# A change to a kernel

A Trainium2 kernel in raw Bass. Each change is traced through the code before it is run; then its result is given, and at the end why.

## The inputs

From the reference program:

~~~python
kernel_name = 'mk_decoder_postln_d1_seqx_r8_9449c5'
~~~

The reference program's inputs, by name, type and shape:

~~~text
x: float32 [32, 64, 128]
ctx_1024: float32 [32, 64, 128]
mask_BxS2_bf1: bool [32, 64]
L0_attn_beta: float32 [16]
L0_attn_Wq: float32 [128, 128]
L0_attn_bq: float32 [128]
L0_attn_Wk: float32 [128, 128]
L0_attn_bk: float32 [128]
L0_attn_Wv: float32 [128, 128]
L0_attn_bv: float32 [128]
L0_attn_Wo: float32 [128, 128]
L0_attn_bo: float32 [128]
L0_xattn_W_q: float32 [128, 128]
L0_xattn_W_kv: float32 [128, 256]
L0_xattn_W_c: float32 [128, 128]
L0_ffn_w_gate: float32 [128, 8]
L0_ffn_c_fc: float32 [8, 128, 384]
L0_ffn_c_proj: float32 [8, 192, 128]
~~~

## The kernel

This version passes the check below. Parts that the changes do not touch are left out, as marked.

~~~python
from contextlib import ExitStack
import numpy as np
import concourse.bass as bass
from concourse import mybir
ALU = mybir.AluOpType
ACT = mybir.ActivationFunctionType
AX = mybir.AxisListType
F32 = mybir.dt.float32
BF16 = mybir.dt.bfloat16
U32 = mybir.dt.uint32
U8 = mybir.dt.uint8
S, B, C = 32, 64, 128
N = S * B
H, D = 16, 8
T = 128
NT = N // T
CT = 4
CH = CT * T
NC = N // CH
G = 4
I = H // G
V9 = D + 1
E, K2, CAP = 8, 2, 512
F = 192
FR = F - 128
ROW = C + 2
RB = 8
EPS = 1e-5
POOL_HEADS, ACT_HEADS, DMA_HEADS = range(0, 8), range(8, 12), range(12, H)
YS = 6
PAIR = [i ^ 1 for i in range(32)]
UNUSED = 1e6
K_ID, K_TRI, K_CAUSAL = 0, 128, 256
K_COSQ, K_SINQ, K_COSK, K_SINK = 288, 352, 416, 480
K_RANK, K_BASE, K_COEF, K_HEAD = 544, 552, 560, 564
K_COLS = K_HEAD + H
# ... lines 37 to 65 left out
def decoder_layer(nc, xT_d, ctxT_d, mask_d, cols_d, bv_d, w1_d, w2_d, wg_d, fc_d, proj_d, const_d, dest_d, blank_d, out):
    with ExitStack() as ctx:
        def sb(name, shape, dt=F32):
            return ctx.enter_context(nc.sbuf_tensor(name, shape, dt))
        def sem(name):
            return ctx.enter_context(nc.semaphore(name))
        slots_d = nc.dram_tensor("slots_d", (E * CAP, ROW), F32, kind="Internal").ap()
        picks_d = nc.dram_tensor("picks_d", (K2 * N, C), F32, kind="Internal").ap()
# ... lines 74 to 103 left out
        O = [sb(f"O{i}", [128, G, I, D]) for i in range(2)]
        OT = [sb(f"OT{i}", [128, T]) for i in range(2 * CT)]
# ... lines 106 to 112 left out
        xlin, ebuf, lbuf, wbuf = ([soft[:, 2 * n + i, :] for i in range(2)] for n in range(4))
# ... lines 114 to 123 left out
        SC = [soft[:, 4 + 2 * i:6 + 2 * i, :].rearrange("p a (h b) -> p (a h) b", b=B) for i in range(2)]
        PT = [work[:, 2 * i:2 * i + 2, :].rearrange("p a (h k s) -> p (a h) k s", k=2, s=S) for i in range(2)]
# ... lines 126 to 147 left out
        Y = [wide[i][:, 0:4, :].rearrange("p a (t c) -> p (a t) c", c=C) for i in range(2)]
        Z = wide[0][:, 4:8, :].rearrange("p a (t c) -> p (a t) c", c=C)
        R = wide[1][:, 4:8, :].rearrange("p a (t c) -> p (a t) c", c=C)
        PS = [ctx.enter_context(nc.psum_tensor(f"PS{i}", [128, 512], F32)) for i in range(3)]
        PSS = [ctx.enter_context(nc.psum_tensor(f"PSS{i}", [128, 2, 512], F32)) for i in range(2)]
        PS7 = ctx.enter_context(nc.psum_tensor("PS7", [128, 512], F32))
        ld_x = [sem(f"ld_x{c}") for c in range(NC)]
        ld_w1, ld_cst, ld_cols, ld_bv = sem("ld_w1"), sem("ld_cst"), sem("ld_cols"), sem("ld_bv")
        ld_ctx, ld_w2, ld_mask, ld_dest = sem("ld_ctx"), sem("ld_w2"), sem("ld_mask"), sem("ld_dest")
        ld_wg, ld_fc, ld_pj, ld_blank = sem("ld_wg"), sem("ld_fc"), sem("ld_pj"), sem("ld_blank")
        z_wide = [sem(f"z_wide{i}") for i in range(2)]
        z_small, z_cos, z_vb, z_vb1 = sem("z_small"), sem("z_cos"), sem("z_vb"), sem("z_vb1")
        init_d = sem("init_d")
        widened = [sem(f"widened{i}") for i in range(2)]
        wide_pool, wide_act = sem("wide_pool"), sem("wide_act")
        w_ready, t_ready = sem("w_ready"), sem("t_ready")
        rope_cos, rope_sin = sem("rope_cos"), sem("rope_sin")
        act_chain, dve_chain, pool_chain = sem("act_chain"), sem("dve_chain"), sem("pool_chain")
        sc_ready, xb_ready = sem("sc_ready"), sem("xb_ready")
        tabs_ready, rows_ready, ones_ready = sem("tabs_ready"), sem("rows_ready"), sem("ones_ready")
        pe_qk, pe_v1, pe_s1, pe_pv, pe_out, pe_t1 = (sem(n) for n in ("pe_qk", "pe_v1", "pe_s1", "pe_pv", "pe_out", "pe_t1"))
        sp_abs, sp_lin, sp_exp, sp_ln, sp_done = (sem(n) for n in ("sp_abs", "sp_lin", "sp_exp", "sp_ln", "sp_done"))
        p1_ready, v1_ready = sem("p1_ready"), sem("v1_ready")
        o_norm, o_ready = sem("o_norm"), sem("o_ready")
        mv_ready, r0_ready, normed = sem("mv_ready"), sem("r0_ready"), sem("normed")
        x1T_ready = sem("x1T_ready")
        pe_rope, rope_mul, rope_done = sem("pe_rope"), sem("rope_mul"), sem("rope_done")
        pe_v2, v2_ready, pe_s2, sub_done, exp_done, pt_ready = (
            sem(n) for n in ("pe_v2", "v2_ready", "pe_s2", "sub_done", "exp_done", "pt_ready"))
        pe_t2, x2T_ready, pe_gate, gate_sub, gate_exp, mem_ready, pe_cum, slot_ready = (
            sem(n) for n in ("pe_t2", "x2T_ready", "pe_gate", "gate_sub", "gate_exp", "mem_ready", "pe_cum", "slot_ready"))
        scattered = sem("scattered")
        et_in = [sem(f"et_in{e}") for e in range(E)]
        pe_te, xeT_ready, pe_h, sil_ready, hid_ready, pe_y, ys_ready = (
# ... lines 182 to 188 left out
        ROPES = [(w, c) for c in range(NC) for w in "kq"]
        def out_psum(t):
            return (PSS[1][:, 0, :] if t < NT else PS[0])[:, (t % CT) * 128:(t % CT) * 128 + 128]
# ... lines 192 to 205 left out
        def widen_wait(eng, u):
            if u < NC:
                eng.wait_ge(sp_done, 2 * u + 1)
            else:
                eng.wait_ge(rope_done, ROPES.index(("k", u - NC)) + 1)
# ... lines 211 to 216 left out
        def widen_pool(pool, u):
            widen_wait(pool, u)
            for h in POOL_HEADS:
                ins = pool.tensor_scalar(wide[u % 2][:, h, :], narrow(u)[:, :], col(K_HEAD + h), 0.0, ALU.mult, ALU.add)
            ins.then_inc(wide_pool, 1)
        def widen_act(act, u):
            widen_wait(act, u)
            for h in ACT_HEADS:
                ins = act.activation(wide[u % 2][:, h, :], narrow(u)[:, :], ACT.Copy, scale=col(K_HEAD + h))
            ins.then_inc(wide_act, 1)
        def weigh(act, e):
            act.wait_ge(pe_y, e + 1)
            if e >= YS:
                act.wait_ge(picked[e - YS], 16 * CT)
            for j in range(CT):
                act.activation(ys[e % YS][:, j, :], PS7[:, j * C:(j + 1) * C], ACT.Copy,
                               scale=et[e][:, j, C + 1:C + 2]).then_inc(ys_ready, 1)
        def expert_psum(e):
            if e % 2:
                return PSS[1][:, 0, :], PSS[1][:, 1, :], PS[1][:, :]
            return PSS[0][:, 0, :], PSS[0][:, 1, :], PS[2][:, :]
        def rope_products(dve, n):
            w, c = ROPES[n]
            dve.wait_ge(pe_rope, n + 1)
            if n == 1:
                dve.wait_ge(tabs_ready, 2)
            if n >= 2:
                dve.wait_ge(rope_done, n - 1)
            if w == "k":
                cos = cst[:, None, K_COSK:K_COSK + B].to_broadcast([128, CH // B, B])
                sin = cst[:, None, K_SINK:K_SINK + B].to_broadcast([128, CH // B, B])
            else:
                cos, sin = (tab[:, c * CH:(c + 1) * CH].rearrange("p (s b) -> p s b", b=B) for tab in (cosq, sinq))
            v = lambda ap: ap[:, :].rearrange("p (s b) -> p s b", b=B)
            dve.stream_shuffle(rb[n % 2][:, :], PS[1][:, :], PAIR).then_inc(rope_cos, 1)
            dve.tensor_tensor(v(ra[n % 2]), v(PS[1]), cos, ALU.mult).then_inc(rope_mul, 1)
            dve.wait_ge(rope_cos, n + 1)
            dve.tensor_tensor(v(rb[n % 2]), v(rb[n % 2]), sin, ALU.mult).then_inc(rope_sin, 1)
        block = ctx.enter_context(nc.Block())
        @block.sync
        def _(sp):
            sp.dma_start(w1[:, :, :], w1_d.rearrange("p (a n) -> p a n", a=4)).then_inc(ld_w1, 16)
            for c in range(NC):
                sp.dma_start(xT[:, c * CH:(c + 1) * CH], xT_d[:, c * CH:(c + 1) * CH]).then_inc(ld_x[c], 16)
            sp.dma_start(ctxT[:, :], ctxT_d).then_inc(ld_ctx, 16)
            sp.dma_start(w2[:, :, :], w2_d.rearrange("p (a n) -> p a n", a=4)).then_inc(ld_w2, 16)
            def widen(u):
                widen_wait(sp, u)
                if u < 2:
                    sp.wait_ge(z_wide[u], 1)
                for h in DMA_HEADS:
                    sp.dma_start(wide[u % 2][D * h:D * h + D, h, :], narrow(u)[D * h:D * h + D, :]).then_inc(widened[u % 2], 16)
            for u in range(2 * NC):
                widen(u)
                if u == 0:
                    sp.dma_start(fc[:, :, :], fc_d.rearrange("p (e f) -> p e f", e=E)).then_inc(ld_fc, 16)
                    sp.dma_start(pj0[:, :, :], proj_d[:, 0:128, :].rearrange("e p n -> p e n")).then_inc(ld_pj, 16)
                    sp.wait_ge(z_small, 1)
                    sp.dma_start(pj1[64:128, :, :], proj_d[:, 128:F, :].rearrange("e p n -> p e n")).then_inc(ld_pj, 16)
                    sp.dma_start(wg[:, :], wg_d).then_inc(ld_wg, 16)
            sp.wait_ge(scattered, 16 * NT * K2)
            for e in range(E):
                sp.dma_start(et[e][:, :, :], slots_d[e * CAP:(e + 1) * CAP, :].rearrange("(p j) n -> p j n", j=CT)).then_inc(et_in[e], 16)
            for e in range(E):
                sp.wait_ge(picked[e], 16 * CT)
            for c in range(NC):
                for k in range(K2):
                    sp.dma_start(Y[k][:, c * CT:(c + 1) * CT, :],
                                 picks_d[k * N + c * CH:k * N + (c + 1) * CH, :].rearrange("(t p) n -> p t n", p=T)).then_inc(y_in[c], 16)
            out_v = out.rearrange("s b n -> (s b) n").rearrange("(t p) n -> p t n", p=T)
            for c in range(NC):
                sp.wait_ge(normed, 2 * NT + CT * (c + 1))
                sp.dma_start(out_v[:, c * CT:(c + 1) * CT, :], R[:, c * CT:(c + 1) * CT, :]).then_inc(stored, 16)
            sp.wait_ge(stored, 16 * NC)
        @block.gpsimd
        def _(pool):
            chain = [0]
            def link(ins):
                chain[0] += 1
                ins.then_inc(pool_chain, 1)
                pool.wait_ge(pool_chain, chain[0])
            first, last = DMA_HEADS[0], DMA_HEADS[-1] + 1
            pool.memset(wide[0][:, first:last, :], 0.0).then_inc(z_wide[0], 1)
            pool.memset(wide[1][:, first:last, :], 0.0).then_inc(z_wide[1], 1)
            pool.memset(pj1[:, :, :], 0.0).then_inc(z_small, 1)
            pool.memset(zero_sb[:, :], 0.0).then_inc(z_cos, 1)
            pool.wait_ge(ld_cst, 16)
            def softplus_rest(c):
                for r in range(2):
                    n = 2 * c + r
                    pool.wait_ge(sp_exp, n + 1)
                    if c:
                        pool.wait_ge(sp_done, n - 1)
                    pool.tensor_scalar(wbuf[r][:, :], ebuf[r][:, :], 1.0, -1.0, ALU.add, ALU.add).then_inc(w_ready, 1)
                    pool.wait_ge(w_ready, n + 1)
                    pool.tensor_tensor(wbuf[r][:, :], ebuf[r][:, :], wbuf[r][:, :], ALU.subtract).then_inc(t_ready, 1)
            softplus_rest(0)
            widen_pool(pool, 0)
            pool.wait_ge(ld_cols, 16)
            for c in range(NC):
                pool.wait_ge(ld_x[c], 16)
            pool.tensor_scalar(xb[:, :], xT[:, :], cols[:, 3:4], 1.0, ALU.add, ALU.mult).then_inc(xb_ready, 1)
            softplus_rest(1)
            widen_pool(pool, 1)
            pool.wait_ge(ld_mask, 16)
            link(pool.tensor_scalar(maskf[:, :], mask8[:, :], 1.0, 0.0, ALU.mult, ALU.add))
            pool.tensor_scalar(mrow[:, :], maskf[:, :], col(K_COEF), 0.0, ALU.mult, ALU.add).then_inc(rows_ready, 1)
            pool.tensor_scalar(nrow[:, :], maskf[:, :], col(K_COEF + 2), col(K_COEF + 1), ALU.mult, ALU.add).then_inc(rows_ready, 1)
            softplus_rest(2)
            widen_pool(pool, 2)
            pool.wait_ge(init_d, 16 * 2 * E)
            m3 = maskf[:, :].rearrange("p (s b) -> p s b", b=B)
            for tab, k in ((cosq, K_COSQ), (sinq, K_SINQ)):
                pool.tensor_tensor(tab[:, :].rearrange("p (s b) -> p s b", b=B), m3,
                                   cst[:, None, k:k + B].to_broadcast([128, S, B]), ALU.mult).then_inc(tabs_ready, 1)
            softplus_rest(3)
            widen_pool(pool, 3)
            def rope_sum(n):
# ... lines 335 to 342 left out
                dst = kT2[c % 2] if w == "k" else qT2[c % 2]
                pool.tensor_tensor(dst[:, :], ra[n % 2][:, :], rb[n % 2][:, :], ALU.add).then_inc(rope_done, 1)
            for n, (w, c) in enumerate(ROPES):
                rope_sum(n)
# ... lines 347 to 356 left out
            for c in range(NC):
                pool.wait_ge(y_in[c], 32)
                pool.tensor_tensor(Z[:, c * CT:(c + 1) * CT, :], Y[0][:, c * CT:(c + 1) * CT, :], Y[1][:, c * CT:(c + 1) * CT, :], ALU.add).then_inc(y_sum, 1)
        @block.scalar
        def _(act):
            chain = [0]
            def link(ins):
                chain[0] += 1
                ins.then_inc(act_chain, 1)
                act.wait_ge(act_chain, chain[0])
# ... lines 367 to 379 left out
            def softplus(c, r):
                n = 2 * c + r
                act.wait_ge(pe_qk, n + 1)
                if c:
                    act.wait_ge(sp_done, n - 1)
                act.activation(ebuf[r][:, :], PS[r][:, :], ACT.Abs, scale=scol[:, 0:1], bias=scol[:, 1 + r:2 + r]).then_inc(sp_abs, 1)
                act.activation(xlin[r][:, :], PS[r][:, :], ACT.Identity, scale=scol[:, 0:1], bias=scol[:, 1 + r:2 + r]).then_inc(sp_lin, 1)
                act.wait_ge(sp_abs, n + 1)
                act.activation(ebuf[r][:, :], ebuf[r][:, :], ACT.Exp, scale=-1.0).then_inc(sp_exp, 1)
                act.wait_ge(sp_exp, n + 1)
                act.activation(lbuf[r][:, :], ebuf[r][:, :], ACT.Ln, bias=1.0).then_inc(sp_ln, 1)
            def v1_copy(t):
                c, i = divmod(t, CT)
                act.wait_ge(pe_v1, c + 1)
                if t == 0:
                    act.wait_ge(z_vb1, 2)
                if t >= 2:
                    act.wait_ge(pe_pv, t - 1)
                for g in range(G):
                    ps = slice(32 * g, 32 * g + 32)
                    ins = act.copy(Vb1[t % 2][ps, :, g, 0:D], PS[2][ps, i * C:(i + 1) * C].rearrange("p (h d) -> p h d", d=D))
                ins.then_inc(v1_ready, 1)
            def norm_start(c):
                a, b = c * CT, (c + 1) * CT
                act.wait_ge(mv_ready, b)
                act.wait_ge(ld_cst, 16)
                link(act.activation(lnv[:, a:b], mv[:, a:b, 1], ACT.Ln, bias=col(K_COEF + 3)))
                act.activation(r0[:, a:b], lnv[:, a:b], ACT.Exp, scale=-0.5).then_inc(r0_ready, 1)
            def x1T_copy(c):
                act.wait_ge(pe_t1, CT * (c + 1))
                dst = x1T[:, :].rearrange("p (s b) -> p b s", b=B)[:, c * 4 * CT:(c + 1) * 4 * CT, :]
                act.copy(dst, PSS[1][:, 1, :].rearrange("p (b s) -> p b s", s=S)).then_inc(x1T_ready, 1)
            softplus(0, 0)
            softplus(0, 1)
            act.wait_ge(ld_cst, 16)
            widen_act(act, 0)
            act.wait_ge(ld_blank, 16)
            act.wait_ge(z_cos, 1)
            for k in range(NT + 8):
                if k < NT:
                    v1_copy(k)
                if k < CT:
                    for e in range(2 * k, 2 * k + 2):
                        rows = slice(e * CAP, (e + 1) * CAP)
                        act.dma_start(slots_d[rows, :].rearrange("(p j) n -> p (j n)", j=4), blank_sb[:, :]).then_inc(init_d, 16)
                        act.dma_start(picks_d[rows, :].rearrange("(p j) n -> p (j n)", j=4), zero_sb[:, :]).then_inc(init_d, 16)
                if k % CT == 0 and k // CT + 1 < NC:
                    softplus(k // CT + 1, 0)
                if k % CT == 1 and k // CT + 1 < NC:
                    softplus(k // CT + 1, 1)
                if k % CT == 2 and k // CT + 1 < NC:
                    widen_act(act, k // CT + 1)
                if k >= 5 and (k - 5) % CT == 0 and (k - 5) // CT < NC:
                    norm_start((k - 5) // CT)
                if k == NT + 1:
                    widen_act(act, NC)
                if k >= 7 and (k - 7) % CT == 0 and (k - 7) // CT < NC:
                    x1T_copy((k - 7) // CT)
            def v2_copy(t):
                c, i = divmod(t, CT)
                act.wait_ge(pe_v2, c + 1)
                if t == 0:
                    act.wait_ge(z_vb, 2)
                if t >= 2:
                    act.wait_ge(pe_pv, NT + t - 1)
                for g in range(G):
                    for k in range(2):
                        src = 32 * (2 * (g // 2) + k)
                        ins = act.copy(Vb2[t % 2][32 * g:32 * g + 32, k, :, g, 0:D],
                                       PS[2][src:src + 32, i * C:(i + 1) * C].rearrange("p (h d) -> p h d", d=D))
                ins.then_inc(v2_ready, 1)
            def exp2(t):
                act.wait_ge(sub_done, t + 1)
                act.activation(SC[t % 2][:, :, :], SC[t % 2][:, :, :], ACT.Exp).then_inc(exp_done, 1)
            def x2T_copy(c):
                act.wait_ge(pe_t2, c + 1)
                if c:
                    act.wait_ge(pe_gate, c)
                act.copy(x2T[:, :], PS[0][:, :]).then_inc(x2T_ready, 1)
            def gate_exp_step(c):
                act.wait_ge(gate_sub, c + 1)
                act.activation(ge[:, :, :], gl[:, :, :], ACT.Exp).then_inc(gate_exp, 1)
            for k in range(NT + 8):
                if k >= 10 and (k - 10) % CT == 0 and (k - 10) // CT < NC:
                    x2T_copy((k - 10) // CT)
                if k < NT:
                    exp2(k)
                    v2_copy(k)
                if k >= 11 and (k - 11) % CT == 0 and (k - 11) // CT < NC:
                    gate_exp_step((k - 11) // CT)
                if k >= 8 and (k - 8) % CT == 0 and (k - 8) // CT < NC:
                    norm_start(NC + (k - 8) // CT)
                if k % CT == 2 and k // CT + 1 < NC:
                    widen_act(act, NC + k // CT + 1)
            for e in range(E):
                act.wait_ge(pe_te, e + 1)
                if e >= 2:
                    act.wait_ge(pe_h, e - 1)
                act.copy(xeT[e % 2][:, :], PS[0][:, :]).then_inc(xeT_ready, 1)
                act.wait_ge(pe_h, e + 1)
                if e >= 2:
                    act.wait_ge(hid_ready, e - 1)
                pa, pm = expert_psum(e)[0], expert_psum(e)[2]
                act.activation(sil[e % 2][:, 0, :], pa, ACT.Silu)
                act.activation(sil[e % 2][64:128, 1, :], pm[0:64, :], ACT.Silu).then_inc(sil_ready, 1)
                if e:
                    weigh(act, e - 1)
            weigh(act, E - 1)
            act.preload_act_table_set("natural_log_exp_and_others")
            for c in range(NC):
                norm_start(2 * NC + c)
        @block.tensor
        def _(pe):
            def project1(c):
                pe.wait_ge(ld_x[c], 16)
                if c == 0:
                    pe.wait_ge(ld_w1, 16)
                for r in range(2):
                    if c:
                        pe.wait_ge(sp_lin, 2 * c - 1 + r)
                    pe.matmul(PS[r][:, :], w1[:, r, :], xT[:, c * CH:(c + 1) * CH], start=True, stop=True).then_inc(pe_qk, 1)
            def project_v1(c):
                if c == 0:
                    pe.wait_ge(ld_bv, 16)
                    pe.wait_ge(ld_cst, 16)
                else:
                    pe.wait_ge(v1_ready, CT * c)
                for i in range(CT):
                    t = c * CT + i
                    pe.matmul(PS[2][:, i * C:(i + 1) * C], ident, bvb[:, :], start=True, stop=False)
                    ins = pe.matmul(PS[2][:, i * C:(i + 1) * C], xT[:, t * T:(t + 1) * T], w1[:, 2, :], start=False, stop=True)
                ins.then_inc(pe_v1, 1)
            def scores1(t):
                c, i = divmod(t, CT)
                if i == 0:
                    pe.wait_ge(sp_done, 2 * c + 2)
                    pe.wait_ge(widened[c % 2], widened_dma(c))
                    pe.wait_ge(wide_pool, c + 1)
                    pe.wait_ge(wide_act, c + 1)
                if t >= 2:
                    pe.wait_ge(p1_ready, t - 1)
                for j in range(G):
                    a = i * T + j * S
                    ins = pe.matmul(PSS[0][32 * j:32 * j + 32, t % 2, :], kT[c % 2][:, a:a + S], wide[c % 2][:, :, a:a + S],
                                    start=True, stop=True)
                ins.then_inc(pe_s1, 1)
            def values1(t):
                pe.wait_ge(p1_ready, t + 1)
                pe.wait_ge(v1_ready, t + 1)
                if t:
                    pe.wait_ge(o_norm, t)
                for i in range(I):
                    for g in range(G):
                        h = I * g + i
                        ins = pe.matmul(pv_psum[32 * g:32 * g + 32, i * G * V9:(i + 1) * G * V9],
                                        P1[t % 2][:, h, :], Vb1[t % 2][:, h, :, :].rearrange("p g v -> p (g v)"), start=True, stop=True)
                ins.then_inc(pe_pv, 1)
# ... lines 537 to 542 left out
            def bank1_free():
                pe.wait_ge(rope_mul, issued["rope"])
                pe.wait_ge(rope_cos, issued["rope"])
                if issued["gate"]:
                    pe.wait_ge(gate_sub, issued["gate"])
                if issued["count"]:
                    pe.wait_ge(slot_ready, issued["count"])
            def project_out(cc):
                layer, c = divmod(cc, NC)
                pe.wait_ge(o_ready, CT * (cc + 1))
                if cc == 0:
                    pe.wait_ge(xb_ready, 1)
                    pe.wait_ge(ld_cst, 16)
                if layer:
                    bank0_free()
                    issued["out"] += 1
                elif c:
                    pe.wait_ge(normed, CT * c)
                res = x1T if layer else xb
                for t in range(cc * CT, (cc + 1) * CT):
                    i = t - layer * NT
                    pe.matmul(out_psum(t), OT[t % (2 * CT)][:, :], w2[:, 3, :] if layer else w1[:, 3, :], start=True, stop=False)
                    ins = pe.matmul(out_psum(t), res[:, i * T:(i + 1) * T], ident, start=False, stop=True)
                ins.then_inc(pe_out, 1)
            def turn1(c):
                if c:
                    pe.wait_ge(x1T_ready, c)
                for i in range(CT):
                    pe.wait_ge(normed, c * CT + i + 1)
                    pe.transpose(PSS[1][:, 1, i * T:(i + 1) * T], x1n[c % 2][:, i, :], ident).then_inc(pe_t1, 1)
            def rope(n):
                w, c = ROPES[n]
                if n == 0:
                    pe.wait_ge(ld_w2, 16)
                    pe.wait_ge(ld_ctx, 16)
                    pe.wait_ge(sp_lin, 2 * NC)
                else:
                    bank1_free()
                issued["rope"] += 1
                if n == 1:
                    pe.wait_ge(x1T_ready, NC)
                src = (ctxT if w == "k" else x1T)[:, c * CH:(c + 1) * CH]
                pe.matmul(PS[1][:, :], w2[:, 1 if w == "k" else 0, :], src, start=True, stop=True).then_inc(pe_rope, 1)
            def values2_in(c):
                if c == 0:
                    pe.wait_ge(v1_ready, NT)
                else:
                    pe.wait_ge(v2_ready, CT * c)
                for i in range(CT):
                    t = c * CT + i
                    ins = pe.matmul(PS[2][:, i * C:(i + 1) * C], ctxT[:, t * T:(t + 1) * T], w2[:, 2, :], start=True, stop=True)
                ins.then_inc(pe_v2, 1)
            def scores2(t):
# ... lines 596 to 618 left out
                ins.then_inc(pe_s2, 1)
            def values2(t):
                pe.wait_ge(pt_ready, t + 1)
                pe.wait_ge(v2_ready, t + 1)
                if t:
                    pe.wait_ge(o_norm, NT + t)
                for i in range(I):
                    for k in range(2):
                        for g in range(G):
                            h = I * g + i
                            ins = pe.matmul(pv_psum[32 * g:32 * g + 32, i * G * V9:(i + 1) * G * V9], PT[t % 2][:, h, k, :],
                                            Vb2[t % 2][:, k, h, :, :].rearrange("p g v -> p (g v)"), start=(k == 0), stop=(k == 1))
                ins.then_inc(pe_pv, 1)
            def turn2(c):
                bank0_free()
                issued["turn"] += 1
                for i in range(CT):
                    t = c * CT + i
                    pe.wait_ge(normed, NT + t + 1)
                    ins = pe.transpose(PS[0][:, i * T:(i + 1) * T], xrow[:, t, 0, 0:C], ident)
                ins.then_inc(pe_t2, 1)
            def gate(c):
                if c == 0:
                    pe.wait_ge(ld_wg, 16)
                bank1_free()
                issued["gate"] += 1
                pe.wait_ge(x2T_ready, c + 1)
                for i in range(CT):
                    ins = pe.matmul(gate_psum[:, i * E:(i + 1) * E], x2T[:, i * T:(i + 1) * T], wg[:, :], start=True, stop=True)
                ins.then_inc(pe_gate, 1)
            def count(c):
                pe.wait_ge(mem_ready, c + 1)
                bank1_free()
                issued["count"] += 1
                if c == 0:
                    pe.wait_ge(ones_ready, 2)
                pe.matmul(cum_psum, tri[:, :], mem[:, :, :].rearrange("p t e -> p (t e)"), start=True, stop=True)
                for j in range(CT):
                    m = CT - j
                    ins = pe.matmul(cum_psum[:, (j + 1) * E:], ones[:, :], mem[:, j:j + 1, :].to_broadcast([128, m, E]),
                                    start=False, stop=True, skip_group_check=True)
                ins.then_inc(pe_cum, 1)
            project1(0)
            for k in range(NT + 8):
                if k % CT == 0 and k < NT:
                    project_v1(k // CT)
                if k % CT == 0 and k // CT + 1 < NC:
                    project1(k // CT + 1)
                if k < NT:
                    scores1(k)
                if 1 <= k <= NT:
                    values1(k - 1)
                if k >= 5 and (k - 5) % CT == 0 and (k - 5) // CT < NC:
                    project_out((k - 5) // CT)
                if k == NT - 2:
                    rope(0)
                if k >= 7 and (k - 7) % CT == 0 and (k - 7) // CT < NC:
                    turn1((k - 7) // CT)
            rope(1)
            for k in range(NT + 9):
                if k < NT:
                    scores2(k)
                if k < NT and k % CT == 0:
                    values2_in(k // CT)
                if k % CT == 1 and k // CT + 1 < NC:
                    rope(2 * (k // CT + 1))
                if k % CT == 3 and k // CT + 1 < NC:
                    rope(2 * (k // CT + 1) + 1)
                if k >= 10 and (k - 10) % CT == 0 and (k - 10) // CT < NC:
                    turn2((k - 10) // CT)
                if 2 <= k <= NT + 1:
                    values2(k - 2)
                for off, step in ((12, count), (10, gate), (7, lambda c: project_out(NC + c))):
                    if k >= off and (k - off) % CT == 0 and (k - off) // CT < NC:
                        step((k - off) // CT)
            def turn_rows(e):
                pe.wait_ge(et_in[e], 16)
                if e:
                    pe.wait_ge(xeT_ready, e)
                for j in range(CT):
                    ins = pe.transpose(PS[0][:, j * T:(j + 1) * T], et[e][:, j, 0:C], ident)
                ins.then_inc(pe_te, 1)
            def hidden(e):
                if e == 0:
                    pe.wait_ge(ld_fc, 16)
                pe.wait_ge(xeT_ready, e + 1)
                if e >= 2:
                    pe.wait_ge(hid_ready, e - 1)
                pa, pg, pm = expert_psum(e)
                x = xeT[e % 2][:, :]
                pe.matmul(pa, fc[:, e, 0:128], x, start=True, stop=True)
                pe.matmul(pg, fc[:, e, 128:256], x, start=True, stop=True)
                pe.matmul(pm[0:64, :], fc[:, e, 256:320], x, start=True, stop=True)
                pe.matmul(pm[64:128, :], fc[:, e, 320:384], x, start=True, stop=True).then_inc(pe_h, 1)
            def expert_out(e):
                if e == 0:
                    pe.wait_ge(ld_pj, 32)
                else:
                    pe.wait_ge(ys_ready, CT * e)
                pe.wait_ge(hid_ready, e + 1)
                for j in range(CT):
                    o = PS7[:, j * C:(j + 1) * C]
                    pe.matmul(o, hid[e % 2][:, 0, j * T:(j + 1) * T], pj0[:, e, :], start=True, stop=False)
                    ins = pe.matmul(o, hid[e % 2][:, 1, j * T:(j + 1) * T], pj1[:, e, :], start=False, stop=True)
                ins.then_inc(pe_y, 1)
            turn_rows(0)
            for e in range(E):
                hidden(e)
                if e + 1 < E:
                    turn_rows(e + 1)
                expert_out(e)
        @block.vector
        def _(dve):
            chain = [0]
            def link(ins):
                chain[0] += 1
                ins.then_inc(dve_chain, 1)
                dve.wait_ge(dve_chain, chain[0])
            for i in range(2):
# ... lines 738 to 741 left out
            def softplus(c, r):
                n = 2 * c + r
                dve.wait_ge(sp_ln, n + 1)
                dve.wait_ge(sp_lin, n + 1)
                link(dve.scalar_tensor_tensor(xlin[r][:, :], xlin[r][:, :], 0.0, lbuf[r][:, :], ALU.max, ALU.add))
                if c >= 2 and r == 0:
                    dve.wait_ge(widened[c % 2], widened_dma(c - 2))
                    dve.wait_ge(wide_pool, c - 1)
                    dve.wait_ge(wide_act, c - 1)
                if c >= 2 and r == 1:
                    dve.wait_ge(pe_s1, CT * (c - 1))
                dve.wait_ge(t_ready, n + 1)
                dst = (qT if r == 0 else kT)[c % 2]
                dve.tensor_tensor(dst[:, :], xlin[r][:, :], wbuf[r][:, :], ALU.add).then_inc(sp_done, 1)
            def causal(t):
                dve.wait_ge(pe_s1, t + 1)
                if t == 0:
                    dve.wait_ge(ld_cst, 16)
                if t >= 2:
                    dve.wait_ge(pe_pv, t - 1)
                dve.tensor_tensor(P1[t % 2][:, :, :], PSS[0][:, t % 2, :].rearrange("p (h s) -> p h s", s=S),
                                  cst[:, None, K_CAUSAL:K_CAUSAL + S].to_broadcast([128, H, S]), ALU.mult).then_inc(p1_ready, 1)
            def attn_out(t):
                dve.wait_ge(pe_pv, t + 1)
                pv = pv_psum.rearrange("p (i g v) -> p i g v", i=I, g=G)
                link(dve.reciprocal(rden[:, t % 2, :, :], pv[:, :, :, D]))
                dve.tensor_tensor(O[t % 2][:, :, :, :].rearrange("p g i d -> p i g d"), pv[:, :, :, 0:D],
                                  rden[:, t % 2, :, :, None].to_broadcast([128, I, G, D]), ALU.mult).then_inc(o_norm, 1)
                dve.wait_ge(o_norm, t + 1)
                if t >= 2 * CT:
                    dve.wait_ge(pe_out, t // CT - 1)
                dve.transpose(OT[t % (2 * CT)][:, :], O[t % 2][:, :, :, :].rearrange("p g i d -> p (g i d)")).then_inc(o_ready, 1)
            def moments(c, src):
# ... lines 775 to 777 left out
                for t in range(c * CT, (c + 1) * CT):
                    dve.bn_aggr(mv[:, t, :], stats[:, t, :]).then_inc(mv_ready, 1)
            def moments_out(c):
                dve.wait_ge(pe_out, c + 1)
                moments(c, out_psum)
            def norm(c, src, dst):
                a, b = c * CT, (c + 1) * CT
                dve.wait_ge(r0_ready, c + 1)
                link(dve.tensor_tensor(r1[:, a:b], r0[:, a:b], r0[:, a:b], ALU.mult))
                link(dve.scalar_tensor_tensor(r1[:, a:b], mv[:, a:b, 1], EPS, r1[:, a:b], ALU.add, ALU.mult))
                link(dve.tensor_scalar(r1[:, a:b], r1[:, a:b], -0.5, 1.5, ALU.mult, ALU.add))
                link(dve.tensor_tensor(rstd[:, a:b], r1[:, a:b], r0[:, a:b], ALU.mult))
                for t in range(a, b):
                    d, s = dst(t), src(t)
                    dve.tensor_scalar(d, s, mv[:, t, 0:1], rstd[:, t:t + 1], ALU.subtract, ALU.mult).then_inc(normed, 1)
            def norm1(c):
                if c >= 2:
                    dve.wait_ge(pe_t1, CT * (c - 1))
                norm(c, out_psum, lambda t: x1n[c % 2][:, t % CT, :])
            def norm2(c):
                norm(NC + c, lambda t: out_psum(t)[:, None, :].to_broadcast([128, K2, C]), lambda t: xrow[:, t - NT, :, 0:C])
            softplus(0, 0)
            softplus(0, 1)
            for k in range(NT + 7):
                if k < NT:
                    causal(k)
                if 1 <= k <= NT:
                    attn_out(k - 1)
                if k >= 5 and (k - 5) % CT == 0 and (k - 5) // CT < NC:
                    moments_out((k - 5) // CT)
                if k % CT == 1 and k // CT + 1 < NC:
                    softplus(k // CT + 1, 0)
                if k % CT == 2 and k // CT + 1 < NC:
                    softplus(k // CT + 1, 1)
                if k == 2:
                    dve.memset(ones[:, :], 1.0).then_inc(ones_ready, 1)
                    dve.tensor_copy(tri[:, :], cst[:, K_TRI:K_TRI + 128]).then_inc(ones_ready, 1)
                    dve.memset(carry[0][:, :], 0.0)
                    dve.memset(mem[:, :, :], 0.0)
                    for i in range(2):
                        link(dve.memset(Vb2[i][:, :, :, :, :].rearrange("p k h g v -> p (k h g v)"), 0.0))
                        for g in range(G):
                            ins = dve.memset(Vb2[i][32 * g:32 * g + 32, :, :, g, D:V9], 1.0)
                        ins.then_inc(z_vb, 1)
                if k >= 6 and (k - 6) % CT == 0 and (k - 6) // CT < NC:
                    norm1((k - 6) // CT)
                if k == NT:
                    rope_products(dve, 0)
            def maxsub(t):
                dve.wait_ge(pe_s2, t + 1)
                link(dve.tensor_reduce(mx2[:, t % 2, :], PSS[t % 2][:, :, :].rearrange("p a (h b) -> p (a h) b", b=B), AX.X, ALU.max))
                if t >= 2:
                    dve.wait_ge(pt_ready, t - 1)
                dve.tensor_tensor(SC[t % 2][:, :, :], PSS[t % 2][:, :, :].rearrange("p a (h b) -> p (a h) b", b=B),
                                  mx2[:, t % 2, :, None].to_broadcast([128, H, B]), ALU.subtract).then_inc(sub_done, 1)
            def turn_probs(t):
                dve.wait_ge(exp_done, t + 1)
                if t >= 2:
                    dve.wait_ge(pe_pv, NT + t - 1)
                dve.transpose(PT[t % 2][:, :, :, :].rearrange("p h k s -> p (h k s)"), SC[t % 2][:, :, :].rearrange("p h b -> p (h b)")).then_inc(pt_ready, 1)
            def route_a(c):
                dve.wait_ge(pe_gate, c + 1)
                p = gate_psum.rearrange("p (t e) -> p t e", e=E)
                link(dve.tensor_reduce(g1[:, :], p, AX.X, ALU.max))
                dve.tensor_tensor(gl[:, :, :], p, g1[:, :, None].to_broadcast([128, CT, E]), ALU.subtract).then_inc(gate_sub, 1)
            def route_b(c):
                dve.wait_ge(gate_exp, c + 1)
                link(dve.tensor_reduce(g1[:, :], ge[:, :, :], AX.X, ALU.add))
# ... lines 846 to 856 left out
                if c:
                    dve.wait_ge(pe_cum, c)
                dve.tensor_tensor(mem[:, 0:CT, :], pick[:, 0, :, :], pick[:, 1, :, :], ALU.add).then_inc(mem_ready, 1)
                dve.tensor_copy(xrow[:, c * CT:(c + 1) * CT, :, C + 1].rearrange("p t k -> p k t"), gm[:, :, :])
            def route_c(c):
                dve.wait_ge(pe_cum, c + 1)
                cum = cum_psum.rearrange("p (t e) -> p t e", e=E)
                link(dve.tensor_tensor(pos[:, :, :], cum[:, 0:CT, :], carry[c % 2][:, None, :].to_broadcast([128, CT, E]), ALU.add))
                dve.tensor_tensor(carry[(c + 1) % 2][:, :], cum[:, CT, :], carry[c % 2][:, :], ALU.add)
                for k in range(K2):
                    link(dve.tensor_tensor(pp[:, k, :, :], pos[:, :, :], pick[:, k, :, :], ALU.mult))
                    link(dve.tensor_tensor(pq[:, k, :, :], pick[:, k, :, :], cst[:, None, K_BASE:K_BASE + E].to_broadcast([128, CT, E]), ALU.mult))
                link(dve.tensor_reduce(psel[:, :, :], pp[:, :, :, :], AX.X, ALU.add))
                link(dve.tensor_reduce(bsel[:, :, :], pq[:, :, :, :], AX.X, ALU.add))
                link(dve.tensor_scalar(over[:, :, :], psel[:, :, :], float(CAP), UNUSED, ALU.is_ge, ALU.mult))
                link(dve.tensor_tensor(psel[:, :, :], psel[:, :, :], bsel[:, :, :], ALU.add))
                dve.tensor_tensor(slot[:, c * CT:(c + 1) * CT, :].rearrange("p t k -> p k t"), psel[:, :, :], over[:, :, :], ALU.add).then_inc(slot_ready, 1)
            rope_products(dve, 1)
            dve.wait_ge(ld_dest, 16)
            dve.tensor_copy(xrow[:, :, :, C].bitcast(U32), dest[:, :, :])
            for k in range(NT + 10):
                for off, step in ((11, route_a), (12, route_b)):
                    if k >= off and (k - off) % CT == 0 and (k - off) // CT < NC:
                        step((k - off) // CT)
                if k < NT:
                    maxsub(k)
                if 3 <= k <= NT + 2:
                    attn_out(NT + k - 3)
                if 1 <= k <= NT:
                    turn_probs(k - 1)
                if k % CT == 1 and k // CT + 1 < NC:
                    rope_products(dve, 2 * (k // CT + 1))
                if k % CT == 3 and k // CT + 1 < NC:
                    rope_products(dve, 2 * (k // CT + 1) + 1)
                for off, step in ((8, lambda c: moments_out(NC + c)), (9, norm2), (13, route_c)):
                    if k >= off and (k - off) % CT == 0 and (k - off) // CT < NC:
                        step((k - off) // CT)
            dve.wait_ge(pe_pv, 2 * NT)
            for i in range(2):
                link(dve.memset(hid[i][0:64, 1, :], 0.0))
            for e in range(E):
                pa, pg, pm = expert_psum(e)
                dve.wait_ge(sil_ready, e + 1)
                if e >= 2:
                    dve.wait_ge(pe_y, e - 1)
                dve.tensor_tensor(hid[e % 2][:, 0, :], sil[e % 2][:, 0, :], pg, ALU.mult)
                dve.tensor_tensor(hid[e % 2][64:128, 1, :], sil[e % 2][64:128, 1, :], pm[64:128, :], ALU.mult).then_inc(hid_ready, 1)
            for c in range(NC + 1):
                if c < NC:
                    dve.wait_ge(y_sum, c + 1)
                    a, b = c * CT, (c + 1) * CT
                    link(dve.tensor_tensor(Z[:, a:b, :], Z[:, a:b, :], xrow[:, a:b, 0, 0:C], ALU.add))
                    moments(2 * NC + c, lambda t: Z[:, t - 2 * NT, :])
                if c:
                    norm(2 * NC + c - 1, lambda t: Z[:, t - 2 * NT, :], lambda t: R[:, t - 2 * NT, :])
# ... lines 912 to 931 left out
def kernel(**inputs):
# ... lines 933 to 936 left out
    for name, a in _lay_out(inputs).items():
        a = np.ascontiguousarray(a)
        arrays[f"in_{name}"] = a
        args.append(nc.dram_tensor(f"in_{name}", a.shape, mybir.dt.from_np(a.dtype), kind="ExternalInput").ap())
    out = nc.dram_tensor("out_0", (S, B, C), F32, kind="ExternalOutput").ap()
# ... lines 942 to 945 left out
~~~

## The check

Each version is built for the chip and then run in the instruction-level simulator with its race detector on. The run must end, and the outputs must be finite and agree with the reference within bounds. A version can fail by a data race, a semaphore race, a deadlock, NaN or inf, wrong values, a read of memory that it has not written, or a refusal by the build. The simulator fills memory that was never written with NaN and refuses most reads of bytes that still belong to an earlier tile. The race detector takes semaphore waits and drains, with what follows from them, as order. Queue order serves between TensorE's matmuls and transposes, except in the row-tile case below; on another engine it does not order a compute instruction's write after an earlier compute instruction's read, whatever the distance. It also counts as data races, when nothing orders them, two engines on one PSUM bank and 32-partition quadrant, reads included; two matmuls from different row tiles of one tiling mode into one bank and quadrant; and two Pool instructions in which different Q7 cores both read or both write the same 16 partitions, the cores being counted from each operand's start partition. A wait on an engine's compute instruction covers its earlier compute instructions. Most reads of SBUF or PSUM bytes last written under another tensor's name are refused, padding included.

## Change 1, to the kernel above

~~~diff
--- before.py
+++ after.py
@@ -24,7 +24,6 @@
 F = 192
 FR = F - 128
 ROW = C + 2
-RB = 8
 EPS = 1e-5
 POOL_HEADS, ACT_HEADS, DMA_HEADS = range(0, 8), range(8, 12), range(12, H)
 YS = 6
@@ -160,7 +159,7 @@
         init_d = sem("init_d")
         widened = [sem(f"widened{i}") for i in range(2)]
         wide_pool, wide_act = sem("wide_pool"), sem("wide_act")
-        w_ready, t_ready = sem("w_ready"), sem("t_ready")
+        t_ready = sem("t_ready")
         rope_cos, rope_sin = sem("rope_cos"), sem("rope_sin")
         act_chain, dve_chain, pool_chain = sem("act_chain"), sem("dve_chain"), sem("pool_chain")
         sc_ready, xb_ready = sem("sc_ready"), sem("xb_ready")
@@ -252,6 +251,8 @@
             dve.tensor_tensor(v(ra[n % 2]), v(PS[1]), cos, ALU.mult).then_inc(rope_mul, 1)
             dve.wait_ge(rope_cos, n + 1)
             dve.tensor_tensor(v(rb[n % 2]), v(rb[n % 2]), sin, ALU.mult).then_inc(rope_sin, 1)
+        def due(k, off):
+            return [(k - off) // CT] if k >= off and (k - off) % CT == 0 and (k - off) // CT < NC else []
         block = ctx.enter_context(nc.Block())
         @block.sync
         def _(sp):
@@ -305,12 +306,10 @@
                 for r in range(2):
                     n = 2 * c + r
                     pool.wait_ge(sp_exp, n + 1)
-                    if c:
-                        pool.wait_ge(sp_done, n - 1)
-                    pool.tensor_scalar(wbuf[r][:, :], ebuf[r][:, :], 1.0, -1.0, ALU.add, ALU.add).then_inc(w_ready, 1)
-                    pool.wait_ge(w_ready, n + 1)
-                    pool.tensor_tensor(wbuf[r][:, :], ebuf[r][:, :], wbuf[r][:, :], ALU.subtract).then_inc(t_ready, 1)
-            softplus_rest(0)
+                    pool.wait_ge(sp_done, n - 1)
+                    link(pool.tensor_scalar(wbuf[r][:, :], ebuf[r][:, :], 1.0, 1.0, ALU.mult, ALU.add))
+                    link(pool.tensor_scalar(wbuf[r][:, :], wbuf[r][:, :], -1.0, 1.0, ALU.mult, ALU.add))
+                    pool.tensor_tensor(wbuf[r][:, :], ebuf[r][:, :], wbuf[r][:, :], ALU.add).then_inc(t_ready, 1)
             widen_pool(pool, 0)
             pool.wait_ge(ld_cols, 16)
             for c in range(NC):
@@ -415,7 +414,7 @@
             widen_act(act, 0)
             act.wait_ge(ld_blank, 16)
             act.wait_ge(z_cos, 1)
-            for k in range(NT + 8):
+            for k in range(NT + 6):
                 if k < NT:
                     v1_copy(k)
                 if k < CT:
@@ -429,12 +428,12 @@
                     softplus(k // CT + 1, 1)
                 if k % CT == 2 and k // CT + 1 < NC:
                     widen_act(act, k // CT + 1)
-                if k >= 5 and (k - 5) % CT == 0 and (k - 5) // CT < NC:
-                    norm_start((k - 5) // CT)
+                for c in due(k, 7):
+                    norm_start(c)
                 if k == NT + 1:
                     widen_act(act, NC)
-                if k >= 7 and (k - 7) % CT == 0 and (k - 7) // CT < NC:
-                    x1T_copy((k - 7) // CT)
+                for c in due(k, 9):
+                    x1T_copy(c)
             def v2_copy(t):
                 c, i = divmod(t, CT)
                 act.wait_ge(pe_v2, c + 1)
@@ -459,32 +458,39 @@
             def gate_exp_step(c):
                 act.wait_ge(gate_sub, c + 1)
                 act.activation(ge[:, :, :], gl[:, :, :], ACT.Exp).then_inc(gate_exp, 1)
-            for k in range(NT + 8):
-                if k >= 10 and (k - 10) % CT == 0 and (k - 10) // CT < NC:
-                    x2T_copy((k - 10) // CT)
+            for k in range(NT + 9):
+                for c in due(k, 12):
+                    gate_exp_step(c)
                 if k < NT:
                     exp2(k)
                     v2_copy(k)
-                if k >= 11 and (k - 11) % CT == 0 and (k - 11) // CT < NC:
-                    gate_exp_step((k - 11) // CT)
-                if k >= 8 and (k - 8) % CT == 0 and (k - 8) // CT < NC:
-                    norm_start(NC + (k - 8) // CT)
-                if k % CT == 2 and k // CT + 1 < NC:
+                for c in due(k, 9):
+                    norm_start(NC + c)
+                if k % CT == 1 and k // CT + 1 < NC:
                     widen_act(act, NC + k // CT + 1)
-            for e in range(E):
+                for c in due(k, 10):
+                    x2T_copy(c)
+            def xeT_copy(e):
                 act.wait_ge(pe_te, e + 1)
                 if e >= 2:
                     act.wait_ge(pe_h, e - 1)
                 act.copy(xeT[e % 2][:, :], PS[0][:, :]).then_inc(xeT_ready, 1)
+            def silu(e):
                 act.wait_ge(pe_h, e + 1)
                 if e >= 2:
                     act.wait_ge(hid_ready, e - 1)
                 pa, pm = expert_psum(e)[0], expert_psum(e)[2]
                 act.activation(sil[e % 2][:, 0, :], pa, ACT.Silu)
                 act.activation(sil[e % 2][64:128, 1, :], pm[0:64, :], ACT.Silu).then_inc(sil_ready, 1)
-                if e:
-                    weigh(act, e - 1)
-            weigh(act, E - 1)
+            xeT_copy(0)
+            xeT_copy(1)
+            silu(0)
+            for e in range(E):
+                if e + 2 < E:
+                    xeT_copy(e + 2)
+                if e + 1 < E:
+                    silu(e + 1)
+                weigh(act, e)
             act.preload_act_table_set("natural_log_exp_and_others")
             for c in range(NC):
                 norm_start(2 * NC + c)
@@ -659,38 +665,41 @@
                                     start=False, stop=True, skip_group_check=True)
                 ins.then_inc(pe_cum, 1)
             project1(0)
-            for k in range(NT + 8):
+            for k in range(NT + 6):
                 if k % CT == 0 and k < NT:
                     project_v1(k // CT)
+                if k < NT:
+                    scores1(k)
                 if k % CT == 0 and k // CT + 1 < NC:
                     project1(k // CT + 1)
-                if k < NT:
-                    scores1(k)
-                if 1 <= k <= NT:
-                    values1(k - 1)
-                if k >= 5 and (k - 5) % CT == 0 and (k - 5) // CT < NC:
-                    project_out((k - 5) // CT)
+                for c in due(k, 7):
+                    project_out(c)
+                if 2 <= k <= NT + 1:
+                    values1(k - 2)
                 if k == NT - 2:
                     rope(0)
-                if k >= 7 and (k - 7) % CT == 0 and (k - 7) // CT < NC:
-                    turn1((k - 7) // CT)
+                for c in due(k, 9):
+                    turn1(c)
             rope(1)
-            for k in range(NT + 9):
+            for k in range(NT + 10):
                 if k < NT:
                     scores2(k)
                 if k < NT and k % CT == 0:
                     values2_in(k // CT)
-                if k % CT == 1 and k // CT + 1 < NC:
+                if k % CT == 0 and k // CT + 1 < NC:
                     rope(2 * (k // CT + 1))
-                if k % CT == 3 and k // CT + 1 < NC:
+                if k % CT == 2 and k // CT + 1 < NC:
                     rope(2 * (k // CT + 1) + 1)
-                if k >= 10 and (k - 10) % CT == 0 and (k - 10) // CT < NC:
-                    turn2((k - 10) // CT)
-                if 2 <= k <= NT + 1:
-                    values2(k - 2)
-                for off, step in ((12, count), (10, gate), (7, lambda c: project_out(NC + c))):
-                    if k >= off and (k - off) % CT == 0 and (k - off) // CT < NC:
-                        step((k - off) // CT)
+                for c in due(k, 8):
+                    project_out(NC + c)
+                for c in due(k, 10):
+                    turn2(c)
+                for c in due(k, 11):
+                    gate(c)
+                for c in due(k, 13):
+                    count(c)
+                if 3 <= k <= NT + 2:
+                    values2(k - 3)
             def turn_rows(e):
                 pe.wait_ge(et_in[e], 16)
                 if e:
@@ -722,10 +731,13 @@
                     ins = pe.matmul(o, hid[e % 2][:, 1, j * T:(j + 1) * T], pj1[:, e, :], start=False, stop=True)
                 ins.then_inc(pe_y, 1)
             turn_rows(0)
+            turn_rows(1)
+            hidden(0)
             for e in range(E):
-                hidden(e)
+                if e + 2 < E:
+                    turn_rows(e + 2)
                 if e + 1 < E:
-                    turn_rows(e + 1)
+                    hidden(e + 1)
                 expert_out(e)
         @block.vector
         def _(dve):
@@ -750,7 +762,11 @@
                     dve.wait_ge(wide_act, c - 1)
                 if c >= 2 and r == 1:
                     dve.wait_ge(pe_s1, CT * (c - 1))
-                dve.wait_ge(t_ready, n + 1)
+                if c:
+                    dve.wait_ge(t_ready, n - 1)
+                else:
+                    link(dve.tensor_scalar(wbuf[r][:, :], ebuf[r][:, :], 1.0, -1.0, ALU.add, ALU.add))
+                    link(dve.tensor_tensor(wbuf[r][:, :], ebuf[r][:, :], wbuf[r][:, :], ALU.subtract))
                 dst = (qT if r == 0 else kT)[c % 2]
                 dve.tensor_tensor(dst[:, :], xlin[r][:, :], wbuf[r][:, :], ALU.add).then_inc(sp_done, 1)
             def causal(t):
@@ -798,17 +814,17 @@
                 norm(NC + c, lambda t: out_psum(t)[:, None, :].to_broadcast([128, K2, C]), lambda t: xrow[:, t - NT, :, 0:C])
             softplus(0, 0)
             softplus(0, 1)
-            for k in range(NT + 7):
+            for k in range(NT + 5):
+                if 3 <= k <= NT + 2:
+                    attn_out(k - 3)
                 if k < NT:
                     causal(k)
-                if 1 <= k <= NT:
-                    attn_out(k - 1)
-                if k >= 5 and (k - 5) % CT == 0 and (k - 5) // CT < NC:
-                    moments_out((k - 5) // CT)
                 if k % CT == 1 and k // CT + 1 < NC:
                     softplus(k // CT + 1, 0)
                 if k % CT == 2 and k // CT + 1 < NC:
                     softplus(k // CT + 1, 1)
+                for c in due(k, 7):
+                    moments_out(c)
                 if k == 2:
                     dve.memset(ones[:, :], 1.0).then_inc(ones_ready, 1)
                     dve.tensor_copy(tri[:, :], cst[:, K_TRI:K_TRI + 128]).then_inc(ones_ready, 1)
@@ -819,8 +835,8 @@
                         for g in range(G):
                             ins = dve.memset(Vb2[i][32 * g:32 * g + 32, :, :, g, D:V9], 1.0)
                         ins.then_inc(z_vb, 1)
-                if k >= 6 and (k - 6) % CT == 0 and (k - 6) // CT < NC:
-                    norm1((k - 6) // CT)
+                for c in due(k, 8):
+                    norm1(c)
                 if k == NT:
                     rope_products(dve, 0)
             def maxsub(t):
@@ -875,22 +891,26 @@
             dve.wait_ge(ld_dest, 16)
             dve.tensor_copy(xrow[:, :, :, C].bitcast(U32), dest[:, :, :])
             for k in range(NT + 10):
-                for off, step in ((11, route_a), (12, route_b)):
-                    if k >= off and (k - off) % CT == 0 and (k - off) // CT < NC:
-                        step((k - off) // CT)
+                if 4 <= k <= NT + 3:
+                    attn_out(NT + k - 4)
+                for c in due(k, 9):
+                    moments_out(NC + c)
                 if k < NT:
                     maxsub(k)
-                if 3 <= k <= NT + 2:
-                    attn_out(NT + k - 3)
                 if 1 <= k <= NT:
                     turn_probs(k - 1)
-                if k % CT == 1 and k // CT + 1 < NC:
+                for c in due(k, 9):
+                    norm2(c)
+                if k % CT == 0 and k // CT + 1 < NC:
                     rope_products(dve, 2 * (k // CT + 1))
-                if k % CT == 3 and k // CT + 1 < NC:
+                if k % CT == 2 and k // CT + 1 < NC:
                     rope_products(dve, 2 * (k // CT + 1) + 1)
-                for off, step in ((8, lambda c: moments_out(NC + c)), (9, norm2), (13, route_c)):
-                    if k >= off and (k - off) % CT == 0 and (k - off) // CT < NC:
-                        step((k - off) // CT)
+                for c in due(k, 11):
+                    route_a(c)
+                for c in due(k, 12):
+                    route_b(c)
+                for c in due(k, 13):
+                    route_c(c)
             dve.wait_ge(pe_pv, 2 * NT)
             for i in range(2):
                 link(dve.memset(hid[i][0:64, 1, :], 0.0))
~~~

### Trace

**Step 1. The diff, hunk by hunk (NT = 16, CT = 4, NC = 4).**
- `RB = 8` goes; `RB` appears in no other printed line.
- `w_ready` goes; the semaphore `t_ready` stays.
- `due(k, off)` yields chunk (k-off)/4 when that is whole and below 4.
- Pool: `softplus_rest` loses its c = 0 call, uses `link`, and rebuilds `wbuf` with three instructions.
- ACT layer 1: 22 trips; `norm_start` at offset 7, `x1T_copy` at 9.
- ACT layer 2: 25 trips; `gate_exp_step` 12, `norm_start` 9, `x2T_copy` 10 and now last in the trip; `widen_act` at k%4 == 1.
- ACT experts: `xeT_copy` and `silu` run one to two experts ahead of `weigh`.
- PE layer 1: `scores1` before `project1`; `project_out` 7, `values1(k - 2)`, `turn1` 9.
- PE layer 2: `rope` at k%4 == 0 and 2, `project_out` 8, `turn2` 10, `gate` 11, `count` 13, then `values2(k - 3)` last.
- PE experts: `turn_rows` two ahead, `hidden` one ahead.
- DVE `softplus`: c = 0 computes `wbuf` itself; otherwise waits `t_ready` at n - 1.
- DVE layer 1: `attn_out(k - 3)` first, `moments_out` 7, `norm1` 8.
- DVE layer 2: `attn_out(NT + k - 4)`, `moments_out` 9, `norm2` 9, routes 11, 12, 13.

**Step 2. Are the softplus buffers and counts sound?**
For n = 0, DVE has waited `sp_ln` 1. ACT's Ln follows `act.wait_ge(sp_exp, n + 1)`, so `ebuf[0]` is final, and both new DVE writes of `wbuf` are linked.
For n = 2, Pool waits `sp_exp` 3 and `sp_done` 1, so DVE has finished with `wbuf[0]`. Pool's last add raises `t_ready` to 1 and DVE waits n - 1 = 1. For n = 7 the wait is 6, the sixth increment.
The value is e + (1 - (1 + e)), which equals the old e - ((1 + e) - 1).
ACT's next Abs into `ebuf[r]` waits `sp_done` n - 1, which follows every Pool and DVE reader. This hunk is ordered.

**Step 3. Does layer 1 make progress with values two trips behind?**
At k = 3, PE issues `scores1(3)` (needs `p1_ready` 2, causal(1)), then `values1(1)` (needs `o_norm` 1). DVE at k = 3 runs `attn_out(0)` first, which needs `pe_pv` 1 from `values1(0)` at PE k = 2. Then causal(3) needs `pe_pv` 2 from `values1(1)`. No circle.
At k = 7, `project_out(0)` needs `o_ready` 4, from `attn_out(3)` at DVE k = 6. ACT's `v1_copy(7)` needs `pe_pv` 6, from `values1(5)` at PE k = 7, and that follows `project_out(0)`. `norm_start(0)` then runs, `norm1(0)` comes at DVE k = 8, and `turn1(0)` at PE k = 9 finds `normed`.
Last trips: `turn1(3)` and `x1T_copy(3)` fall at k = 21, inside 22 trips; `norm1(3)` is at DVE k = 20, inside 21. Layer 1 ends.

**Step 4. Do the earlier rope steps overwrite `wide` under a reader?**
`widen_act` for u = 6 writes `wide[0]` after `rope_done` 5. `rope_products(4)` is in DVE trip 4, after `maxsub(4)` waited `pe_s2` 5, so `scores2(0..3)` are complete. For u = 7, `maxsub(8)` likewise waits `pe_s2` 9. Closed for `wide`; the destination waits of `rope_sum` and the waits of `scores2` are left out.

**Step 5. Can ACT reach `norm_start(4)` in layer 2?**
It comes at ACT k = 9 by `for c in due(k, 9): norm_start(NC + c)`, after `v2_copy(9)` in the same trip.
`v2_copy(9)` has `act.wait_ge(pe_pv, NT + t - 1)`, so it waits for `pe_pv` 24. Layer 1 leaves 16 and each `values2(t)` adds one, so 24 is reached by `values2(7)`.
PE now issues `values2(k - 3)`, so `values2(7)` belongs to k = 10, and it is the last statement of that trip.
Before it in PE trip 10 stands `for c in due(k, 10): turn2(c)`, so `turn2(0)` comes first. Its `pe.wait_ge(normed, NT + t + 1)` asks for `normed` 17.
`normed` is 16 after layer 1. The 17th comes from `norm2(0)` in DVE trip 9, whose `norm` has `dve.wait_ge(r0_ready, c + 1)` with c = 4, so `r0_ready` 5. Layer 1 gave four; the fifth is the second instruction of `norm_start(4)` on ACT.

**Step 6. Is that a closed circle?**
ACT `v2_copy(9)` waits for PE `values2(7)`. PE stands at `turn2(0)` ahead of it, waiting for DVE `norm2(0)`. DVE waits for ACT `norm_start(4)`, which is behind `v2_copy(9)`. Each of the three blocks on an in-order instruction stream, so none can be passed.
Could `pe_pv` reach 24 otherwise? The only printed increments are the ends of `values1` and `values2`. The left-out `scores2` lines end in `pe_s2`, and `bank0_free` can only add waits to PE. Could `normed` reach 17 otherwise? Only `norm` raises it, and layer-2 calls start with `norm2(0)`.
The old order escaped: `norm_start(4)` followed `v2_copy(8)`, which needed `pe_pv` 23 from `values2(6)` at PE k = 8, two trips before `turn2(0)`.

**Step 7. A second place of the same kind.**
`x2T_copy(0)` is now behind `v2_copy(10)`, which needs `pe_pv` 25, `values2(8)` at PE k = 11. `gate(0)` in PE trip 11 precedes it and waits `x2T_ready` 1. This would also lock, were the first passed.

**Step 8. The expert pipeline.**
`xeT_copy(2)` waits `pe_te` 3 and `pe_h` 1; PE issues `hidden(0)` before `turn_rows(2)`, which waits `xeT_ready` 2, already given by `xeT_copy(1)`. `hidden(2)` waits `hid_ready` 1, and DVE gives it after `silu(0)`. `weigh(0)` follows `silu(1)`, and `expert_out(0)` follows `hidden(1)`. `sil`, `hid` and `xeT` each keep their two-slot waits. No fault shows here.

**Step 9. Weighing.**
The printed lines traced order the `softplus`, `wide` and expert accesses. The circle of Step 5 depends on instruction order and counts alone, so it holds on every schedule and precedes routing and the experts. The forecast is a deadlock in layer 2, around trips 9 and 10, with ACT, PE and DVE waiting on `pe_pv` 24, `normed` 17 and `r0_ready` 5.

Verdict before the run: it deadlocks (chance of passing: 3 in 100).

### Result

The version deadlocked.

~~~text
DeadlockException: Deadlock detected!
simulate(): machine quiescent with 31 timeline(s) still parked — deadlock:
  core 0 I-101: parked on SemWait { wait: SyncWait { sync_type: semaphore, id: 159, ant_name: Some("rope_done"), wait_mode: sem_ge_imm, wait_value: Some(5), wait_reg: None }, receive_overhead_ns: 0 }
  core 0 I-1805: parked on SemWait { wait: SyncWait { sync_type: semaphore, id: 161, ant_name: Some("v2_ready"), wait_mode: sem_ge_imm, wait_value: Some(4), wait_reg: None }, receive_overhead_ns: 29 }
  core 0 I-281: parked on SemWait { wait: SyncWait { sync_type: semaphore, id: 158, ant_name: Some("rope_mul"), wait_mode: sem_ge_imm, wait_value: Some(5), wait_reg: None }, receive_overhead_ns: 8 }
  core 0 I-3194: parked on SemWait { wait: SyncWait { sync_type: semaphore, id: 141, ant_name: Some("pe_pv"), wait_mode: sem_ge_imm, wait_value: Some(18), wait_reg: None }, receive_overhead_ns: 7 }
  core 0 I-848: parked on SemWait { wait: SyncWait { sync_type: semaphore, id: 141, ant_name: Some("pe_pv"), wait_mode: sem_ge_imm, wait_value: Some(18), wait_reg: None }, receive_overhead_ns: 8 }
[cut]
~~~

## Trying a fix

The message stops earlier than Step 5. `v2_ready` 4 is PE's `values2_in(1)` in trip 4. The two `pe_pv` 18 waits are ACT's `v2_copy(3)` and DVE's `turn_probs(3)`. Layer 1 leaves 16, so 18 comes from `values2(1)`; the change made it `values2(k - 3)`, last in trip 4, behind `values2_in(1)`. `rope_done` 5 (SP's `widen(6)`) and `rope_mul` 5 (likely Pool's `rope_sum(4)`) follow, since `rope(4)` is behind too. Values must precede `values2_in`; that keeps the lag of three. It also clears `turn2` and `gate`, but not Step 5 wholly: `values2(7)` needs `o_norm` 23 from DVE trip 10, after `norm2(0)`, whose `norm_start(4)` stands behind `v2_copy(9)`. So `norm_start` must precede `v2_copy` in its trip.

~~~diff
--- before.py
+++ after.py
@@ -462,9 +462,9 @@
                 for c in due(k, 12):
                     gate_exp_step(c)
+                for c in due(k, 9):
+                    norm_start(NC + c)
                 if k < NT:
                     exp2(k)
                     v2_copy(k)
-                for c in due(k, 9):
-                    norm_start(NC + c)
                 if k % CT == 1 and k // CT + 1 < NC:
                     widen_act(act, NC + k // CT + 1)
@@ -685,4 +685,6 @@
                 if k < NT:
                     scores2(k)
+                if 3 <= k <= NT + 2:
+                    values2(k - 3)
                 if k < NT and k % CT == 0:
                     values2_in(k // CT)
@@ -699,6 +701,4 @@
                 for c in due(k, 13):
                     count(c)
-                if 3 <= k <= NT + 2:
-                    values2(k - 3)
             def turn_rows(e):
                 pe.wait_ge(et_in[e], 16)
~~~

In trip 4, `values2(1)` now frees `v2_copy(3)` before `values2_in(1)`. At trip 9, `norm_start(4)` needs only `moments_out(4)`, so `norm2(0)` finishes and DVE trip 10 can give `o_norm` 23 to `values2(7)`. `values2(8)` likewise precedes `gate(0)`, freeing `x2T_copy(0)`. No count changes. The risk is a hidden wait in `scores2` or `rope_sum`, or a race in the later phases that the run never reached; the printed waits show none. Chance of passing: 84 in 100.

The patched version passed the check.

The run confirms that the two moves together end the deadlock; the patched version was not run on a chip. The patch cures the fault and keeps the lag of three. It gives up the change's placing of `values2` last in the PE trip. Neither hunk was run alone; that the `norm_start` move is needed is deduced from the printed counts. The forecast's "needs only `moments_out(4)`" is false: `norm_start` also waits `ld_cst` 16, and on ACT it follows `v2_copy(8)`. The `rope_mul` reading and part of the risk rest on left-out lines.

## Why change 1 failed

The deciding rule comes from the code: a wait stuck on an in-order instruction stream holds all that follows, including the increment it needs. Before the change, `values2(k - 2)` put `values2(1)` in PE trip 3, a trip ahead of the refill `values2_in(1)`. A chip would hang too; the Trainium skill on debugging hangs lists unsatisfiable semaphore waits as a cause.

The trace in hindsight. Right outcome by a wrong cause. No step examined `values2_in`. Step 9's "around trips 9 and 10, with ACT, PE and DVE waiting on `pe_pv` 24, `normed` 17 and `r0_ready` 5" is false: the stop is at trip 4. Its "holds on every schedule" is false too: no schedule reaches that circle. Step 6's "PE stands at `turn2(0)`" is false for the same reason: PE stands at `values2_in(1)`.

Steps 5 and 6 deduced the lock; their counts hold (16 + 9 - 1 = 24), as do Step 7's (25). Both are latent circles that no run reached. The patched version has neither: `norm_start(4)` precedes `v2_copy(9)`, and `x2T_copy(0)` follows `v2_copy(10)`, fed by `values2(8)` in PE trip 11, now before `gate(0)`. Step 4 left `scores2` and `rope_sum` open, and Step 6 leaned on unseen `scores2` and `bank0_free`; the deadlock's message does not settle those.

To carry over. When a step of a software pipeline is moved later on its queue, take every wait that now stands ahead of it there, refills among them, and recount whether the awaited increment depends, through the other engines, on the moved step. Walk from the first chunk boundary, because the earliest circle hides the later ones.
